# A change to a kernel

A Trainium2 kernel in Tile. Each change is traced through the code before it is run; then its result is given, and at the end why.

## The inputs

From the reference program:

~~~python
kernel_name = 'mk_seq_preln_d1_jaxref_r4_29c9e0'
_drawn_inputs = setup_inputs
def setup_inputs(seed: int=0):
    np.random.seed(seed)
    _w = jnp.asarray
    def _L0_attn_setup():
        import jax, jax.numpy as jnp
        import numpy as np
        NUM_HEADS = 16
        def _l2_normalize_complex(z):
            n = jnp.sqrt(jnp.sum(jnp.abs(z) ** 2, axis=-1, keepdims=True))
            return z / n
        key = jax.random.key(seed)
        k1, k2, k3, k4 = jax.random.split(key, 4)
        B, S, D = (4, 1024, 512)
        scale = 1.0 / np.sqrt(D)
        return {'x': jax.random.normal(k1, (B, S, D), dtype=jnp.float32), 'W_q': jax.random.normal(k2, (D, D), dtype=jnp.float32) * scale, 'W_kv': jax.random.normal(k3, (D, D), dtype=jnp.float32) * scale, 'W_o': jax.random.normal(k4, (D, D), dtype=jnp.float32) * scale}
    _L0_attn_in = _L0_attn_setup()
    def _L0_ffn_setup():
        import jax, jax.numpy as jnp
        import numpy as np
        B, S, H, I = (1, 64, 512, 1536)
        def _quantized_matmul(x, w, scale):
            wq = w.astype(jnp.float8_e4m3fn).astype(x.dtype)
            y = jnp.einsum('bsi,io->bso', x, wq)
            return y * scale
        key = jax.random.key(seed)
        ks = jax.random.split(key, 7)
        return {'x': jax.random.normal(ks[0], (B, S, H), dtype=jnp.float32), 'gate_w': jax.random.normal(ks[1], (H, I), dtype=jnp.float32) * 0.02, 'up_w': jax.random.normal(ks[2], (H, I), dtype=jnp.float32) * 0.02, 'down_w': jax.random.normal(ks[3], (I, H), dtype=jnp.float32) * 0.02, 'gate_scale': jax.random.uniform(ks[4], (I,), dtype=jnp.float32, minval=0.5, maxval=1.5), 'up_scale': jax.random.uniform(ks[5], (I,), dtype=jnp.float32, minval=0.5, maxval=1.5), 'down_scale': jax.random.uniform(ks[6], (H,), dtype=jnp.float32, minval=0.5, maxval=1.5)}
    _L0_ffn_in = _L0_ffn_setup()
    _d = {'L0_attn_x': _L0_attn_in['x'], 'L0_attn_W_q': _L0_attn_in['W_q'], 'L0_attn_W_kv': _L0_attn_in['W_kv'], 'L0_attn_W_o': _L0_attn_in['W_o'], 'L0_ffn_gate_w': _L0_ffn_in['gate_w'], 'L0_ffn_up_w': _L0_ffn_in['up_w'], 'L0_ffn_down_w': _L0_ffn_in['down_w'], 'L0_ffn_gate_scale': _L0_ffn_in['gate_scale'], 'L0_ffn_up_scale': _L0_ffn_in['up_scale'], 'L0_ffn_down_scale': _L0_ffn_in['down_scale']}
    _x0 = _d['L0_attn_x']
    _d['L0_attn_x'] = jax.random.normal(jax.random.fold_in(jax.random.key(seed), 1), (4, 512, 512), dtype=_x0.dtype)
    del _x0
    return _d
def setup_inputs(seed=0):
    import zlib
    import numpy as np
    out = dict(_drawn_inputs(seed))
    spreads = {}
    factors = {}
    for name, (base, spread) in spreads.items():
        noise = np.random.default_rng([zlib.crc32(name.encode()), seed]).standard_normal(out[name].shape)
        drawn = base * np.exp(spread * noise) if base else spread * noise
        out[name] = jnp.asarray(drawn.astype(out[name].dtype))
    for name, factor in factors.items():
        out[name] = (out[name] * factor).astype(out[name].dtype)
    return out
~~~

## The kernel

This version passes the check below.

~~~python
from contextlib import ExitStack
import concourse.bass as bass
import concourse.tile as tile
from concourse import mybir
from concourse._compat import with_exitstack
F32 = mybir.dt.float32
I32 = mybir.dt.int32
F32R = mybir.dt.float32r
AF = mybir.ActivationFunctionType
ALU = mybir.AluOpType
AX = mybir.AxisListType
PSUM = bass.MemoryType.PSUM
P = 128
HD = 32
HK = HD // 2
EPS = 1e-5
E4M3_MIN_NORMAL = 2.0**-6
E4M3_OVERFLOW = 464.0
ROUNDER = 1.5 * 2.0**20
DOWN = 2.0**-40
HUGE = 2.0**127
@with_exitstack
def tile_fft_attention_then_fp8_ffn(
    ctx: ExitStack,
    tc: tile.TileContext,
    x: bass.AP,
    xT: bass.AP,
    w_q: bass.AP,
    w_kv: bass.AP,
    w_oT: bass.AP,
    gate_w: bass.AP,
    up_w: bass.AP,
    down_w: bass.AP,
    gate_scale: bass.AP,
    up_scale: bass.AP,
    down_scale: bass.AP,
    tables: bass.AP,
    out: bass.AP,
):
    nc = tc.nc
    B, S, D = x.shape
    FF = gate_w.shape[1]
    H = D // HD
    KC = D // P
    MC = FF // P
    TC = S // P
    NB = FF // S
    ctx.enter_context(tc.manual_schedule())
    const = ctx.enter_context(tc.tile_pool(name="const", bufs=1))
    big = ctx.enter_context(tc.tile_pool(name="big", bufs=7))
    work = ctx.enter_context(tc.tile_pool(name="work", bufs=2))
    ps = ctx.enter_context(tc.tile_pool(name="ps", bufs=2, space=PSUM))
    dram = ctx.enter_context(tc.tile_pool(name="dram", bufs=1, space=bass.MemoryType.DRAM))
    XB = 7
    chunks = [(b, c) for b in range(B) for c in range(TC)]
    N = len(chunks)
    tab = const.tile([P, 4, P], F32, name="tab")
    nc.sync.dma_start(tab[:, 0, :], tables[:, 0, :])
    fwd, ident, inv, tri = (tab[:, i, :] for i in range(4))
    xt, xTs = {}, {}
    def load_xT(i):
        xTs[i] = work.tile([P, KC, P], F32, tag="xT", name=f"xT_{i}", bufs=3)
        nc.sync.dma_start(xTs[i], xT[i])
    def load_x(i):
        b, c = chunks[i]
        t = work.tile([P, D], F32, tag="x", name=f"x_{b}_{c}", bufs=XB)
        nc.sync.dma_start(t, x[b, c * P : (c + 1) * P, :])
        xt[i] = t
    def big_tile(name, dtype=F32):
        return big.tile([P, KC, D], dtype, tag="big", name=name)
    raw = []
    for i, w in enumerate((w_kv, w_q, w_oT)):
        t = big_tile(f"raw{i}")
        for j in range(KC):
            nc.sync.dma_start(t[:, j, :], w[j * P : (j + 1) * P, :])
            if (i, j) == (0, 1):
                load_x(0)
                nc.sync.dma_start(tab[:, 1, :], tables[:, 1, :])
        raw.append(t)
        if i == 0:
            load_xT(0)
        elif i == 1:
            load_x(1)
            load_xT(1)
            nc.sync.dma_start(tab[:, 2:, :], tables[:, 2:, :])
    eps = const.tile([P, 1], F32, name="eps")
    nc.gpsimd.memset(eps, EPS)
    over = const.tile([P, 1], F32, name="over")
    nc.gpsimd.memset(over, -E4M3_OVERFLOW * DOWN * HUGE)
    table = const.tile([P, 1], F32, name="table")
    nc.gpsimd.memset(table, 0.0)
    nc.scalar.activation(table, table, AF.Silu)
    nhalf = const.tile([P, H], F32, name="nhalf")
    nc.gpsimd.memset(nhalf, -0.5)
    tri_r = const.tile([P, P], F32R, name="tri_r")
    wg = const.tile([P, KC, FF], F32R, name="wg")
    wu = const.tile([P, KC, FF], F32R, name="wu")
    wd = const.tile([P, MC, D], F32R, name="wd")
    y_all = dram.tile([B, TC, P, D], F32, name="y_all")
    xn_all = dram.tile([B, TC, P, D], F32, name="xn_all")
    qv_all = dram.tile([N, P, D], F32, name="qv_all")
    wkv = big_tile("wkv")
    wq = big_tile("wq")
    wo = big_tile("wo")
    def fold_in(pw, r, j):
        for i in range(KC):
            nc.tensor.matmul(
                pw[i][:, j * P : (j + 1) * P],
                lhsT=r[:, j, i * P : (i + 1) * P],
                rhs=fwd,
                start=True,
                stop=True,
            )
    def folded(w, pw):
        for i in range(KC):
            (nc.scalar.copy, nc.vector.tensor_copy)[i % 2](w[:, i, :], pw[i])
    def fold_out(w, r):
        for j in range(KC):
            pw = ps.tile([P, D], F32, tag="acc", name="pw", bufs=4)
            nc.tensor.matmul(pw, lhsT=inv, rhs=r[:, j, :], start=True, stop=True)
            (nc.vector.tensor_copy, nc.scalar.copy)[j % 2](w[:, j, :], pw)
    U1 = 12
    QN = 1024
    QH = QN // D
    units = []
    for n in range(NB):
        for dst, src in ((wg, gate_w), (wu, up_w), (wd, down_w)):
            for k in range(0, KC, QH):
                if src is down_w:
                    to = dst[:, n * KC + k : n * KC + k + QH, :]
                else:
                    to = dst[:, k : k + QH, n * D : (n + 1) * D]
                units.append((to, src, n, k))
    staged = {}
    quant = {}
    def load_unit(u):
        _, src, n, k = units[u]
        if k == 0:
            t = big_tile("rawf")
            if src is down_w:
                rows = src[n * KC * P : (n + 1) * KC * P, :]
            else:
                rows = src[:, n * D : (n + 1) * D]
            nc.sync.dma_start(t, rows.rearrange("(k p) n -> p k n", p=P))
            staged[u] = staged[u + 1] = t
    def quant_abs(u):
        k = units[u][3]
        w = staged[u][:, k : k + QH, :]
        a = work.tile([P, QH, D], F32, tag="qa", name=f"qa_{u}")
        nc.scalar.activation(a, w, AF.Abs, scale=DOWN)
        quant[u] = (w, a)
    def quant_step(u, in_rounds):
        w, a = quant[u]
        m = work.tile([P, QH, D], F32, tag="qm", name=f"qm_{u}")
        nc.vector.tensor_scalar(
            m.bitcast(I32), a.bitcast(I32), 0x7F800000, None, ALU.bitwise_and
        )
        if in_rounds:
            nc.scalar.activation(a, a, AF.Identity, scale=HUGE, bias=over)
        else:
            nc.gpsimd.tensor_scalar(a, a, -E4M3_OVERFLOW * DOWN, HUGE, ALU.add, ALU.mult)
        quant[u] = (w, a, m)
    def quant_floor(u):
        _, a, m = quant[u]
        nc.vector.scalar_tensor_tensor(m, a, E4M3_MIN_NORMAL * DOWN, m, ALU.max, ALU.max)
    def quant_add(u):
        w, a, m = quant[u]
        nc.vector.scalar_tensor_tensor(a, m, ROUNDER / DOWN, w, ALU.mult, ALU.add)
    def quant_sub(u):
        _, a, m = quant[u]
        nc.vector.scalar_tensor_tensor(units[u][0], m, -ROUNDER / DOWN, a, ALU.mult, ALU.add)
    parts = [(quant_step, 0)]
    for u in range(len(units)):
        parts += [(quant_floor, u), (quant_add, u)]
        if u + 1 < len(units):
            parts.append((quant_step, u + 1))
        parts.append((quant_sub, u))
    wanted = []
    def next_parts(n, in_rounds=False):
        for f, u in parts[:n]:
            if f is quant_step:
                f(u, in_rounds)
                if in_rounds and units[u][3] == 0 and u + QH < U1:
                    wanted.append(u + QH)
            else:
                f(u)
            if f is quant_add and u + 1 < len(units):
                quant_abs(u + 1)
        del parts[:n]
    def stats(src, name):
        less = work.tile([P, 1], F32, tag="less", name=f"less_{name}", bufs=4)
        rstd = work.tile([P, 1], F32, tag="dev", name=f"dev_{name}", bufs=6)
        each = work.tile([P, D], F32, tag="end", name=f"each_{name}", bufs=1)
        nc.scalar.activation(each, src, AF.Identity, accum_out=less)
        nc.scalar.activation(less, less, AF.Copy, scale=-1.0 / D)
        nc.scalar.activation(each, src, AF.Square, bias=less, accum_out=rstd)
        nc.scalar.activation(rstd, rstd, AF.Identity, scale=1.0 / D, bias=eps)
        nc.gpsimd.tensor_tensor(rstd, rstd, nhalf[:, 0:1], ALU.pow)
        return less, rstd
    def normed(src, less_rstd, name):
        less, rstd = less_rstd
        xn = work.tile([P, D], F32, tag="xn", name=f"xn_{name}")
        nc.vector.tensor_scalar(xn, src, less, rstd, ALU.add, ALU.mult)
        return xn
    def transpose(src, name):
        pt = ps.tile([P, KC, P], F32, tag="tp", name=f"pt_{name}")
        for k in range(KC):
            nc.tensor.transpose(pt[:, k, :], src[:, k * P : (k + 1) * P], ident)
        return pt
    def blocks(z, there, tokens):
        nc.sync.dma_start(there, tokens)
        src = there.rearrange("(i t) (k j f) -> j t k i f", t=HD, j=P // HD, f=HD)
        for j in range(P // HD):
            nc.sync.dma_start(
                z[j * HD : (j + 1) * HD].rearrange("t k (i f) -> t k i f", f=HD), src[j]
            )
    def turned(t, z):
        nc.vector.transpose(t.rearrange("p k n -> p (k n)"), z.rearrange("p k n -> p (k n)"))
    def heads(t):
        return t.rearrange("p (h f) -> p h f", f=HD)
    st_x, rows, xns, pqs, sss, rns, qns, kns, carries, cums, qvs, zs, qvTs, pos = (
        {} for _ in range(14)
    )
    def nm(i):
        return "%d_%d" % chunks[i]
    def x_stats(i):
        st_x[i] = stats(xt[i], nm(i))
    def x_row(i):
        rows[i] = ps.tile([P, KC, P], F32, tag="tp", name=f"row_{nm(i)}")
        nc.tensor.transpose(rows[i][:, 0, :], st_x[i][0].to_broadcast([P, P]), ident)
    def x_center(i):
        row = rows.pop(i)[:, 0:1, :].to_broadcast([P, KC, P])
        nc.vector.tensor_tensor(xTs[i], xTs[i], row, ALU.add)
    def spectrum(i, j):
        if j == 1:
            pqs[i] = {}
        pq = ps.tile([P, D], F32, tag="acc", name=f"pq{j}_{nm(i)}", bufs=4)
        w = (wq, wkv)[j]
        for k in range(KC):
            nc.tensor.matmul(
                pq, lhsT=xTs[i][:, k, :], rhs=w[:, k, :], start=k == 0, stop=k == KC - 1
            )
        pqs[i][j] = pq
    def squares(i, j):
        squared(i, j)
        summed(i, j)
    def squared(i, j):
        sq = sss[i, j] = work.tile([P, D], F32, tag="tmp", name=f"sq{j}_{nm(i)}")
        nc.scalar.activation(sq, pqs[i][j], AF.Square, scale=st_x[i][1])
    def summed(i, j):
        sq = sss[i, j]
        ss = work.tile([P, H], F32, tag=f"ss{j}", name=f"ss{j}_{nm(i)}")
        nc.vector.tensor_reduce(ss, heads(sq), AX.X, ALU.add)
        sss[i, j] = ss
    def norms(i, j):
        rns[i, j] = work.tile([P, H], F32, tag=f"rn{j}", name=f"rn{j}_{nm(i)}")
        nc.gpsimd.tensor_tensor(rns[i, j], sss.pop((i, j)), nhalf, ALU.pow)
    def scaled(i, j, t):
        nc.vector.scalar_tensor_tensor(
            heads(t),
            heads(pqs[i][j]),
            st_x[i][1],
            rns[i, j].unsqueeze(2).to_broadcast([P, H, HD]),
            ALU.mult,
            ALU.mult,
        )
    def k_scaled(i):
        kn = work.tile([P, D], F32, tag="kn", name=f"kn_{nm(i)}", bufs=1)
        scaled(i, 1, kn)
        if i in carries:
            row = carries.pop(i)
            nc.vector.tensor_tensor(kn[:1, :], kn[:1, :], row, ALU.add)
        kh = work.tile([P, D], F32R, tag="kh", name=f"kh_{nm(i)}", bufs=3)
        kl = work.tile([P, D], F32R, tag="kl", name=f"kl_{nm(i)}", bufs=3)
        nc.scalar.copy(kh, kn)
        kns[i] = (kn, kh, kl)
    def k_low(i):
        kn, kh, kl = kns[i]
        nc.vector.tensor_tensor(kl, kn, kh.bitcast(F32), ALU.subtract)
    def q_scaled(i):
        qns[i] = work.tile([P, D], F32, tag="qn", name=f"qn_{nm(i)}")
        scaled(i, 0, qns[i])
    def running(i):
        cum = ps.tile([P, D], F32, tag="b", name=f"cum_{nm(i)}")
        for n, v in enumerate(kns[i][1:]):
            nc.tensor.matmul(cum, lhsT=tri_r, rhs=v, start=n == 0, stop=n == 1)
        cums[i] = cum
    def carry(i):
        if chunks[i][1] + 1 < TC:
            end = work.tile([P, D], F32, tag="end", name=f"end_{nm(i)}", bufs=1)
            nc.scalar.copy(end[P - 32 :, :], cums[i][P - 32 :, :])
            row = work.tile([1, D], F32, tag="row", name=f"row_{nm(i)}", bufs=1)
            nc.scalar.dma_start(row, end[P - 1 :, :])
            carries[i + 1] = row
    def products(i):
        qn, cum = qns.pop(i), cums.pop(i)
        qv = work.tile([P, D], F32, tag="qv", name=f"qv_{nm(i)}", bufs=1)
        cross = work.tile([P, D], F32, tag="cross", name=f"cross_{nm(i)}", bufs=1)
        qh, ch, xh = heads(qn), heads(cum), heads(cross)
        nc.vector.tensor_tensor(qv, qn, cum, ALU.mult)
        nc.vector.tensor_tensor(xh[:, :, :HK], qh[:, :, :HK], ch[:, :, HK:], ALU.mult)
        nc.vector.tensor_tensor(xh[:, :, HK:], qh[:, :, HK:], ch[:, :, :HK], ALU.mult)
        qvs[i] = (qv, cross)
    def combined(i):
        qv, cross = qvs[i]
        vh, xh = heads(qv), heads(cross)
        on = nc.gpsimd if i > 0 else nc.vector
        on.tensor_tensor(vh[:, :, 1:HK], vh[:, :, 1:HK], vh[:, :, HK + 1 :], ALU.subtract)
        on.tensor_tensor(vh[:, :, HK + 1 :], xh[:, :, 1:HK], xh[:, :, HK + 1 :], ALU.add)
    def v_blocks(i):
        zs[i] = work.tile([P, KC, P], F32, tag="z", name=f"zv_{nm(i)}", bufs=1)
        blocks(zs[i], qv_all[i], qvs.pop(i)[0])
    def v_turn(i):
        qvTs[i] = work.tile([P, KC, P], F32, tag="qvT", name=f"qvT_{nm(i)}", bufs=1)
        turned(qvTs[i], zs.pop(i))
    def project(i, tag="b"):
        po = ps.tile([P, D], F32, tag=tag, name=f"po_{nm(i)}")
        qvT = qvTs.pop(i)
        for k in range(KC):
            nc.tensor.matmul(
                po, lhsT=qvT[:, k, :], rhs=wo[:, k, :], start=k == 0, stop=k == KC - 1
            )
        pos[i] = po
    def finish(i):
        b, c = chunks[i]
        y = xt.pop(i)
        nc.vector.tensor_tensor(y, pos.pop(i), y, ALU.add)
        nc.sync.dma_start(y_all[b, c], y)
    ys, yhs, yls, st_y = {}, {}, {}, {}
    def load_y(b):
        ys[b] = big_tile(f"ys_{b}")
        nc.sync.dma_start(ys[b], y_all[b].rearrange("c p d -> p c d"))
    def y_stats(b, c):
        st_y[b, c] = stats(ys[b][:, c, :], f"f{b}_{c}")
    def y_norm(b, c):
        xns["y", b, c] = normed(ys[b][:, c, :], st_y.pop((b, c)), f"f{b}_{c}")
    def y_transpose(b, c):
        if c == 0:
            yhs[b] = big_tile(f"yh_{b}", F32R)
            yls[b] = big_tile(f"yl_{b}", F32R)
        pt = transpose(xns.pop(("y", b, c)), f"f{b}_{c}")
        s = slice(c * P, (c + 1) * P)
        hi, lo = yhs[b][:, :, s], yls[b][:, :, s]
        nc.scalar.copy(hi, pt)
        nc.vector.tensor_tensor(lo, pt, hi.bitcast(F32), ALU.subtract)
    def y_blocks(b, c):
        z = work.tile([P, KC, P], F32, tag="x", name=f"z_{b}_{c}", bufs=XB)
        blocks(z, xn_all[b, c], xns.pop(("y", b, c)))
        xns["z", b, c] = z
    def y_turn(b, c):
        if c == 0:
            yhs[b] = big_tile(f"yh_{b}", F32R)
            yls[b] = big_tile(f"yl_{b}", F32R)
        z = xns.pop(("z", b, c))
        t = work.tile([P, KC, P], F32, tag="xT", name=f"t_{b}_{c}", bufs=3)
        turned(t, z)
        s = slice(c * P, (c + 1) * P)
        hi, lo = yhs[b][:, :, s], yls[b][:, :, s]
        nc.scalar.copy(hi, t)
        nc.gpsimd.tensor_tensor(lo, t, hi.bitcast(F32), ALU.subtract)
    fused, pds = {}, {}
    STEPS = B * MC
    def inner(n, on_pe, between):
        b, m = divmod(n, MC)
        pgu = []
        for j, w in enumerate((wg, wu)):
            p = ps.tile([P, S], F32, tag="b", name=f"gu{j}_{b}_{m}")
            for k in range(KC):
                for v in (yhs[b], yls[b]):
                    nc.tensor.matmul(
                        p,
                        lhsT=w[:, k, m * P : (m + 1) * P],
                        rhs=v[:, k, :],
                        start=k == 0 and v is yhs[b],
                        stop=k == KC - 1 and v is yls[b],
                    )
            pgu.append(p)
            if j == 0:
                on_pe(n, 0)
        g = work.tile([P, S], F32, tag="tmp", name=f"g_{b}_{m}")
        nc.scalar.activation(g, pgu[0], AF.Silu, scale=gus[:, 0, m : m + 1])
        f = work.tile([P, S], F32, tag="qn", name=f"f_{b}_{m}")
        nc.vector.scalar_tensor_tensor(f, pgu[1], gus[:, 1, m : m + 1], g, ALU.mult, ALU.mult)
        fh = work.tile([P, S], F32R, tag="kh", name=f"fh_{b}_{m}", bufs=3)
        fl = work.tile([P, S], F32R, tag="kl", name=f"fl_{b}_{m}", bufs=3)
        nc.scalar.copy(fh, f)
        between(n)
        nc.vector.tensor_tensor(fl, f, fh.bitcast(F32), ALU.subtract)
        fused[n] = (fh, fl)
        on_pe(n, 1)
    def down(steps):
        b = steps[0] // MC
        if steps[0] % MC == 0:
            pds[b] = [
                ps.tile([P, D], F32, tag="acc", name=f"pd_{b}_{c}", bufs=4) for c in range(TC)
            ]
        for c in range(TC):
            for n in steps:
                m = n % MC
                for v in fused[n]:
                    nc.tensor.matmul(
                        pds[b][c],
                        lhsT=v[:, c * P : (c + 1) * P],
                        rhs=wd[:, m, :],
                        start=m == 0 and v is fused[n][0],
                        stop=m == MC - 1 and v is fused[n][1],
                    )
        if steps[-1] % MC == MC - 1:
            for c in range(TC):
                o = work.tile([P, D], F32, tag="x", name=f"o_{b}_{c}", bufs=XB)
                nc.vector.tensor_tensor(o, pds[b][c], dsc, ALU.mult)
                add = nc.vector if b == B - 1 and c % 2 else nc.gpsimd
                add.tensor_tensor(o, o, ys[b][:, c, :], ALU.add)
                nc.sync.dma_start(out[b, c * P : (c + 1) * P, :], o)
    def pair(n):
        return range(2 * n, 2 * n + 2) if 0 <= n < TC // 2 else ()
    def at(f, i, *more):
        if 0 <= i < N:
            f(i, *more)
    pkv = [ps.tile([P, D], F32, tag="acc", name=f"pkv{i}", bufs=4) for i in range(KC)]
    for j in range(KC):
        fold_in(pkv, raw[0], j)
    x_stats(0)
    x_row(0)
    folded(wkv, pkv)
    x_center(0)
    pw = [ps.tile([P, D], F32, tag="b", name=f"pw{i}") for i in range(2)]
    pw.append(ps.tile([P, D], F32, tag="tp", name="pw2"))
    pw.append(ps.tile([P, D], F32, tag="acc", name="pw3", bufs=4))
    fold_in(pw, raw[1], 0)
    x_stats(1)
    nc.vector.tensor_copy(tri_r, tri)
    load_x(2)
    load_xT(2)
    load_unit(0)
    spectrum(0, 1)
    squares(0, 1)
    norms(0, 1)
    for j in range(1, KC):
        fold_in(pw, raw[1], j)
    folded(wq, pw)
    x_row(1)
    x_center(1)
    quant_abs(0)
    k_scaled(0)
    fold_out(wo, raw[2])
    k_low(0)
    next_parts(1, True)
    spectrum(0, 0)
    squared(0, 0)
    running(0)
    carry(0)
    x_stats(2)
    next_parts(1, True)
    summed(0, 0)
    norms(0, 0)
    next_parts(1, True)
    gus = const.tile([P, 2, MC], F32, name="gus")
    dsc = const.tile([P, D], F32, name="dsc")
    nc.sync.dma_start(gus[:, 0, :], gate_scale)
    nc.sync.dma_start(gus[:, 1, :], up_scale)
    nc.sync.dma_start(dsc, down_scale.partition_broadcast(P))
    load_x(3)
    load_xT(3)
    spectrum(1, 1)
    squares(1, 1)
    norms(1, 1)
    x_row(2)
    x_center(2)
    q_scaled(0)
    products(0)
    combined(0)
    load_unit(wanted.pop())
    v_blocks(0)
    spectrum(1, 0)
    squares(1, 0)
    k_scaled(1)
    k_low(1)
    norms(1, 0)
    given = [4 if i in (2, 5, 7, 9, 11) else 3 for i in range(N - 3)] + [2, 2, 0]
    for i in range(2, N):
        spectrum(i, 1)
        at(load_xT, i + 2)
        if i > 2:
            k_scaled(i - 1)
            at(finish, i - 4)
        at(load_x, i + 2)
        if i > 2:
            k_low(i - 1)
        squared(i, 1)
        if i == 2:
            x_stats(3)
        next_parts(given[i] // 3, True)
        if i > 2:
            q_scaled(i - 1)
        summed(i, 1)
        norms(i, 1)
        if i == 2:
            q_scaled(1)
        for c in pair(i - (N - 4)):
            y_stats(0, c)
        spectrum(i, 0)
        next_parts((given[i] + 1) // 3, True)
        at(x_row, i + 1)
        running(i - 1)
        squared(i, 0)
        carry(i - 1)
        at(x_center, i + 1)
        products(i - 1)
        combined(i - 1)
        v_blocks(i - 1)
        if i == N - 6:
            load_y(0)
        while wanted:
            load_unit(wanted.pop())
        if i == N - 1:
            y_transpose(0, TC - 2)
            y_transpose(0, TC - 1)
        summed(i, 0)
        norms(i, 0)
        for c in pair(i - (N - 3)):
            y_norm(0, c)
        next_parts((given[i] + 2) // 3, True)
        at(x_stats, i + 2)
        at(project, i - 3)
        v_turn(i - 2)
        if i == N - 2:
            y_transpose(0, 0)
            y_transpose(0, 1)
    load_unit(U1)
    load_y(1)
    finish(N - 4)
    k_scaled(N - 1)
    k_low(N - 1)
    q_scaled(N - 1)
    def on_pe(n, part):
        if part == 1 and n == 0:
            running(N - 1)
            products(N - 1)
            combined(N - 1)
            v_blocks(N - 1)
            project(N - 3, "tp")
    def between(n):
        if 0 < n < MC:
            next_parts(1)
    def behind(n):
        b, m = divmod(n, MC)
        if n == 1:
            load_unit(U1 + QH)
            finish(N - 3)
            v_turn(N - 2)
        elif n == 2:
            project(N - 2, "tp")
            v_turn(N - 1)
        elif n == 3:
            finish(N - 2)
            project(N - 1, "tp")
            load_unit(U1 + 2 * QH)
        elif n == 4:
            finish(N - 1)
        if b + 1 < B:
            if m == 0 and b > 0:
                load_y(b + 1)
            if 0 <= m - 7 < TC:
                y_turn(b + 1, m - 7)
            if 0 <= m - 4 < TC:
                y_norm(b + 1, m - 4)
                y_blocks(b + 1, m - 4)
        if b == 0:
            next_parts(2)
        if b + 1 < B and 0 <= m - 3 < TC:
            y_stats(b + 1, m - 3)
    for n in range(STEPS + 1):
        if n < STEPS:
            inner(n, on_pe, between)
        if n == STEPS:
            down([n - 2, n - 1])
        elif n == STEPS - 1:
            down([n - 2])
        elif 0 < n < STEPS - 2:
            down([n - 1])
        if n < STEPS:
            behind(n)
def _tables():
    import numpy as np
    n = np.arange(HD)[:, None]
    k = np.arange(1, HK)[None, :]
    a = 2.0 * np.pi * ((n * k) % HD) / HD
    one, alt = np.ones((HD, 1)), 1.0 - 2.0 * (n % 2)
    rt = 1.0 / np.sqrt(HD)
    fwd = np.concatenate([one * rt, np.cos(a) / 4, alt * rt, np.sin(a) / 4], axis=1)
    inv = np.concatenate([one, np.cos(a), alt, np.sin(a)], axis=1) / HD
    t = np.zeros((P, 4, P), np.float32)
    t[:, 0] = np.kron(np.eye(P // HD), fwd)
    t[:, 1] = np.eye(P)
    t[:, 2] = np.kron(np.eye(P // HD), inv)
    t[:, 3] = np.triu(np.ones((P, P)))
    return t
def kernel(**inputs):
    import numpy as np
    import concourse.bacc as bacc
    from concourse.bass_utils import run_bass_kernel_spmd
    def turned(v):
        return np.asarray(v).reshape(-1, P, v.shape[-1] // P, P).transpose(0, 3, 2, 1)
    def chunked(v):
        return np.ascontiguousarray(np.asarray(v).reshape(-1, P).T)
    given = {k: np.asarray(v) for k, v in inputs.items()}
    sent = {
        "x": given["L0_attn_x"],
        "xT": turned(given["L0_attn_x"]),
        "w_q": given["L0_attn_W_q"],
        "w_kv": given["L0_attn_W_kv"],
        "w_oT": given["L0_attn_W_o"].T,
        "gate_w": given["L0_ffn_gate_w"],
        "up_w": given["L0_ffn_up_w"],
        "down_w": given["L0_ffn_down_w"],
        "gate_scale": chunked(given["L0_ffn_gate_scale"]),
        "up_scale": chunked(given["L0_ffn_up_scale"]),
        "down_scale": given["L0_ffn_down_scale"],
        "tables": _tables(),
    }
    nc = bacc.Bacc("TRN2", target_bir_lowering=False, num_devices=1)
    arrays, args = {}, []
    for name, a in sent.items():
        a = np.ascontiguousarray(a)
        arrays[f"in_{name}"] = a
        args.append(
            nc.dram_tensor(f"in_{name}", a.shape, mybir.dt.from_np(a.dtype), kind="ExternalInput").ap()
        )
    args.append(nc.dram_tensor("out_0", given["L0_attn_x"].shape, F32, kind="ExternalOutput").ap())
    with tile.TileContext(nc) as tc:
        tile_fft_attention_then_fp8_ffn(tc, *args)
    r = run_bass_kernel_spmd(nc, [arrays], core_ids=[0])
    return r.results[0]["out_0"]
~~~

## The check

Each version is built for the chip and then run in the instruction-level simulator with its race detector on. The run must end, and the outputs must be finite and agree with the reference within bounds. A version can fail by a data race, a semaphore race, a deadlock, NaN or inf, wrong values, a read of memory that it has not written, or a refusal by the build. The simulator fills memory that was never written with NaN and refuses most reads of bytes that still belong to an earlier tile. Tile gives a tile its slot at its first write; tiles of one tag take their slots in the order in which the code first writes them, while other ready work may be reordered; a deadlock over slots is found when the kernel is built.

## Change 1, to the kernel above

~~~diff
--- before.py
+++ after.py
@@ -190,7 +190,7 @@
     def stats(src, name):
         less = work.tile([P, 1], F32, tag="less", name=f"less_{name}", bufs=4)
         rstd = work.tile([P, 1], F32, tag="dev", name=f"dev_{name}", bufs=6)
-        each = work.tile([P, D], F32, tag="end", name=f"each_{name}", bufs=1)
+        each = work.tile([P, D], F32, tag="tmp", name=f"each_{name}")
         nc.scalar.activation(each, src, AF.Identity, accum_out=less)
         nc.scalar.activation(less, less, AF.Copy, scale=-1.0 / D)
         nc.scalar.activation(each, src, AF.Square, bias=less, accum_out=rstd)
@@ -477,7 +477,7 @@
     k_scaled(1)
     k_low(1)
     norms(1, 0)
-    given = [4 if i in (2, 5, 7, 9, 11) else 3 for i in range(N - 3)] + [2, 2, 0]
+    given = [4 if i in (2,) else 3 for i in range(N - 3)] + [2, 2, 0]
     for i in range(2, N):
         spectrum(i, 1)
         at(load_xT, i + 2)
~~~

### Trace

1. The diff, in order.
   - Hunk 1: in `stats`, scratch `each` ([128, 512] F32) moves from tag `end` (bufs=1) to tag `tmp` (pool bufs=2). It now shares slots with `sq` in `squared` and `g` in `inner`.
   - Hunk 2: `given` holds 4 only at index 2. Indices 5, 7, 9 and 11 drop from 4 to 3, so fewer quantization parts are emitted in the attention rounds. This touches the timing of `wg`, `wu`, `wd`, tags `qa`, `qm`, `big`, and list `wanted`.

2. Tag `tmp`: can `each` wait on a slot whose reader comes behind it?
   - Start: `squared(0, 0)` writes sq, `x_stats(2)` writes each, then `summed(0, 0)` reads sq. That is two live tiles for two slots. The previous sq was already read by `summed(0, 1)`.
   - Trip i=2: `squared(2, 1)`, `x_stats(3)`, `summed(2, 1)`, again two.
   - Later `x_stats(i + 2)` comes after `summed(i, 0)`.
   - In the FFN, g is read by f inside `inner`, before `y_stats`.
   - Both writes of `each` are on ScalarE, and its size equals that of sq. No slot cycle and no growth arises.

3. Size of the parts list. NB = 1536/512 = 3, three weights, two k values each, so 18 units (0..17). `parts` begins with step 0. Each unit then adds floor, add, next step and sub, the last unit without a step. The sub of unit u is part number 4u+5 (u < 17); the total is 72.

4. Parts emitted before `inner(0)`.
   - Before the loop: three calls of `next_parts(1, True)` give 3.
   - A trip emits given//3 + (given+1)//3 + (given+2)//3 = given: 4 gives 1+1+2, 3 gives 1+1+1, 2 gives 0+1+1, 0 gives none.
   - N = 16. i=2 gives 4, i=3..12 give 30, i=13 and 14 give 4, i=15 gives 0: 38. The total is 41; the old code had 45.

5. Staging of raw weights. Step 8 is part 32. It now falls in i=11 (31 parts after i=10), where `while wanted` loads unit 10. `quant_abs(10)` comes with add 9, part 39, at i=13. Its staging exists. `load_y(0)` at i=10 still precedes that load.

6. Tag `big` with 7 slots: does `load_unit(U1 + QH)` in `behind(1)` find one? Live are wo, rawf of unit 10, ys_0, yh_0, yl_0, rawf of unit 12 and ys_1. The last read of unit 10's rawf is add 11, part 47. At that point 44 parts are emitted, so the release comes behind the load, in `between(2)`. The load sits on the sync queue and the release on VectorE. The z block DMAs that VectorE needs were issued earlier, and no work up to add 11 needs a later sync DMA. The code already has this shape: `v_blocks(i - 1)` writes the single `z` slot ahead of `v_turn(i - 2)`. No cycle shows.

7. Are the weights written before `inner` reads them? `inner(m)` reads columns m*128.. of `wg` and `wu`, all four k, before its own `between`.
   - `behind(0)` emits 2; each later n up to 11 emits 1 in `between` and 2 in `behind`. Before the matmuls of `inner(n)`, n ≥ 1, the count is 43 + 3(n-1) = 40 + 3n.
   - m=0: needs units 0..3, part 17; 41 present.
   - m=4: needs units 6..9, part 41; 52 present.
   - m=8: needs units 12..15. Sub 15 is part 4*15+5 = 65; the count is 40+24 = 64.

8. The missing part. Unit 15 is `wu`, n=2, k=2: `dst[:, 2:4, 1024:1536]`. Its only writer is `quant_sub(15)`. At m=8, j=1, k=2, the matmul uses `lhsT=w[:, k, m * P : (m + 1) * P]`, columns 1024:1152 of `wu[:, 2, :]`. `next_parts(1)` in `between(8)` emits the sub after it. Could dependency tracking put the sub first? The read precedes the write in code, so the recorded relation is write after read and the sub is held behind the matmul. With the old 45 the count was 68, above 65. `wu` is a const tile with no other writer, so these bytes are unwritten.

9. `wd` units 16 and 17: part 72 is needed by `down([8])`, called before `behind(8)`. After `between(8)` there are 65, so `down([8])` reads `wd[:, 8, :]` before sub 16 and sub 17 exist. Was that so before? `STEPS` = 48, and the loop calls `down([n - 1])` after `inner(n)`, so step 8 goes down after `inner(9)`: 41+2+24+1 = 68 parts. Sub 16 is part 69, so it is missing too. The old count was 72, exact. This corrects the first sentence of this step about when the down matmul runs; the shortfall remains.

10. Weighing: the tag change holds. The slower quantization leaves `inner(8)` reading a never-written region of `wu`, on every schedule, and `down([8])` follows with `wd`. The slot wait of step 6 is only a remote build risk. The forecast is a read of unwritten memory, met first at step 8 of the FFN.

Verdict before the run: it reads memory that it has not written, or goes out of bounds (chance of passing: 3 in 100).

### Result

The version read memory that it had not written, or went out of bounds.

~~~text
RuntimeError: Attempt to read data for sbuf tensor wu_109 (id: 20) accessed memory that's uninitialized
~~~

## Trying a fix

Step 8 already found this fault: wu_109 of the message is the `wu` tile, reached before `quant_sub(15)`, part 65 against a count of 64. Step 9's `wd` shortfall is the same slip. A faster FFN pace in `behind` mends both and keeps both hunks.

~~~diff
--- before.py
+++ after.py
@@ -568,5 +568,5 @@
                 y_blocks(b + 1, m - 4)
         if b == 0:
-            next_parts(2)
+            next_parts(3)
         if b + 1 < B and 0 <= m - 3 < TC:
             y_stats(b + 1, m - 3)
~~~

Before `inner(n)`, n from 1, the count becomes 40 + 4n, capped at 72: 56 at n=4 against 41, 72 at n=8 against 65. All 72 precede `down([8])`. Units 14 and 16 stay staged before adds 13 and 15, parts 55 and 63. `load_unit(U1 + QH)` still precedes add 11, now part 47 in `behind(1)`, so its wait shortens. No tile is added; a slot wait remains the small risk. Chance of passing: 92 in 100.

The patched version passed the check.

The run confirms the cause: with three parts per `behind` the check passes, though the patched version was not run on a chip. The patch cures the fault, since each late write of `wu` and `wd` now precedes its reader in the code. It gives up some spread: the parts end before `inner(8)`. Raising `next_parts(1)` in `between` to 2 instead would give 39 + 4n, so 71 there, still above 65, and all 72 before `down([8])`; this is untried. Hunk 2 was not tested alone.

## Why change 1 failed

The rule comes from the code: a part that `next_parts` emits after a matmul cannot supply that matmul, because its write is then tracked as one behind the read. Before the change, four more parts from `given` put each producer ahead of its reader: 68 before `inner(8)`, and exactly 72 before `down([8])`. A chip would be harmed too: by the code's order the matmul would multiply whatever SBUF held in place of the up weights (not run).

The trace in hindsight. The forecast was right, and steps 4, 7 and 8 decided it; 41, 64, 65 and the old 68 recount correctly.

Step 9 has false words: "part 72 is needed by `down([8])`, called before `behind(8)`". `down([8])` reads `wd[:, 8, :]`, which is unit 16, part 69. It is called after `inner(9)`, hence after `behind(8)`. The step corrected the timing but left the 72. The shortfall it found holds: 68 parts stand there against 69. The patched version has all 72 there and lacks it.

The doubt of step 6 is settled: the failing version was built and ran, so no slot cycle over `big` stopped it. Step 2 is supported by the patched version, which keeps `each` under tag `tmp`.

To carry over. When a change thins out or delays a schedule of deferred producer steps, number the steps and compare the cumulative count with the step each consumer needs, at the first read of each step's output.
